# A change to a kernel

A Trainium2 kernel in raw Bass. Each change is traced through the code before it is run; then its result is given, and at the end why.

## The inputs

From the reference program:

~~~python
kernel_name = 'mk_perceiver_d2_seqx_r8_f1fff7'
~~~

The reference program's inputs, by name, type and shape:

~~~text
x: float32 [2, 128, 256]
ctx_2048: float32 [2, 2048, 256]
mask_BxS2_bk0: bool [2, 2048]
L0_attn_A_log: float32 [256, 16]
L0_attn_D: float32 [256]
L0_attn_W_xproj: float32 [288, 256]
L0_ffn_W: float32 [256, 256]
L0_ffn_bias: float32 [256]
L0_ffn_rw1: float32 [64, 256]
L0_ffn_rb1: float32 [64]
L0_ffn_rw2: float32 [32, 64]
L0_ffn_rb2: float32 [32]
L0_ffn_A: float32 [16, 16, 256]
L0_ffn_B: float32 [16, 256, 16]
L0_ffn_gates: float32 [16]
L1_attn_Wq: float32 [256, 2048]
L1_attn_bq: float32 [2048]
L1_attn_Wc: float32 [256, 1]
L1_attn_bc: float32 [1]
L1_attn_Wk: float32 [256, 128]
L1_attn_bk: float32 [128]
L1_attn_Wv: float32 [256, 128]
L1_attn_bv: float32 [128]
L1_attn_Wlk: float32 [256, 2048]
L1_attn_blk: float32 [2048]
L1_attn_Wlv: float32 [256, 2048]
L1_attn_blv: float32 [2048]
L1_attn_qn_w: float32 [128]
L1_attn_kn_w: float32 [128]
L1_attn_sink_k: float32 [16, 128]
L1_attn_sink_v: float32 [16, 128]
L1_attn_Wo: float32 [2048, 256]
L1_attn_bo: float32 [256]
L1_ffn_W1: float32 [8, 256, 512]
L1_ffn_b1: float32 [8, 512]
L1_ffn_W2: float32 [8, 512, 512]
L1_ffn_b2: float32 [8, 512]
L1_ffn_W3: float32 [8, 512, 256]
L1_ffn_b3: float32 [8, 256]
L1_ffn_Wg: float32 [256, 8]
L1_ffn_bg: float32 [8]
~~~

## The kernel

This version passes the check below. Parts that the changes do not touch are left out, as marked.

~~~python
import math
from contextlib import ExitStack
import numpy as np
import concourse.bass as bass
from concourse import mybir
F32 = mybir.dt.float32
F32R = mybir.dt.float32r
BF16 = mybir.dt.bfloat16
U32 = mybir.dt.uint32
U8 = mybir.dt.uint8
ALU = mybir.AluOpType
ACT = mybir.ActivationFunctionType
X_AXIS = mybir.AxisListType.X
P = 128
NB = 2
D = 256
KD = D // P
KEYS = 2048
NCH = KEYS // P
H0, HD0 = 16, 16
HPG = 4
NHG = H0 // HPG
NG = NB * NHG
HALF_K = KEYS // 2
REP = 12
PARTS = 6
QROWS = PARTS * HD0
SROWS = QROWS + 2
VW = 32
MASKED0 = -10000.0
HIDE = -1.0e30
NS = 16
MAX_AT = [0, 0, 1, 2, 3, 4, 4, 5, 6, 7, 8, 8, 9, 10, 11, 12]
SPREAD_AT = [(5, c) for c in range(8, 15)] + [(6, c) for c in (0, 1, *range(4, 11))]
NE0, RANK, HID0 = 16, 16, 64
NH, HD, BLK, NC = 16, 128, 16, 8
SW = P + NC + 1
ROPE = 64
HALF = ROPE // 2
PROJECTIONS = ([(0, j, n) for j in range(2) for n in range(4)] + [(0, 2, 0), (0, 2, 1)]
               + [(1, j, n) for j in range(2) for n in range(4)] + [(0, 2, 2), (0, 2, 3)] + [(1, 2, n) for n in range(4)])
NE, FF = 8, 512
MF = FF // P
W1, W2, W3 = KD * FF, MF * FF, MF * D
RAW = 4
def view(region, start, words, dtype=F32):
    part = region[:, start:start + words]
    return part if dtype == F32 else part.bitcast(dtype)
def perceiver_program(nc, io, out):
    ctx = ExitStack()
    sems = {}
    with ctx:
        def sb(name, shape, dt=F32):
            return ctx.enter_context(nc.sbuf_tensor(name, shape, dt))
        def S(name):
            if name not in sems:
                sems[name] = ctx.enter_context(nc.semaphore(name))
            return sems[name]
        with nc.sbuf_tensor("reg_a", [P, 16384], F32) as reg_a, nc.sbuf_tensor("reg_b", [P, 26112], F32) as reg_b:
            pass
        part_a = sb("part_a", [P, 16384], F32R)
        part_b = sb("part_b", [P, 26112], F32R)
        ctxT = reg_a[:, 0:8192].rearrange("p (b h k) -> p b h k", b=NB, h=KD)
        ctxN = reg_a[:, 8192:16384].rearrange("p (b c d) -> p b c d", b=NB, c=NCH)
        kS = [view(reg_b, 4096 * i, 4096, BF16).rearrange("p (j k) -> p j k", j=HPG) for i in range(3)]
        ctxK = reg_a[:, 0:8192].rearrange("p (b j k) -> p b j k", b=NB, j=HPG)
        part_at = [((reg_b, 12288), (reg_b, 14336), (reg_b, 16384)), ((reg_a, 0), (reg_a, 2048), (reg_b, 18432))]
        ks3 = [[view(r, a, 2048, BF16).rearrange("p (j k) -> p j k", j=HPG) for r, a in ats] for ats in part_at]
        va = [reg_b[:, 20480 + 2048 * i:20480 + 2048 * (i + 1)].rearrange("p (c j w) -> p c j w", c=NCH, j=HPG)
              for i in range(2)]
        pT = [reg_b[:, 24576 + 512 * i:24576 + 512 * (i + 1)] for i in range(3)]
        bc_row = [reg_b[:, a:a + 4096].rearrange("p (n l) -> p n l", n=2 * NS) for a in (12288, 0)]
# ... lines 73 to 77 left out
        p3 = [reg_b[:, 16384 + 2048 * b:16384 + 2048 * (b + 1)] for b in range(NB)]
        p3T = [reg_b[:, 20480 + 2048 * b:20480 + 2048 * (b + 1)].rearrange("p (c q) -> p c q", c=NCH)
               for b in range(NB)]
        roped = reg_b[:, 16384:18432].rearrange("p (h d) -> p h d", h=NH)
# ... lines 82 to 91 left out
        def weights_of(region, at, gap):
            one = region[:, at:at + W1].rearrange("p (k n) -> p k n", k=KD)
            two = region[:, at + gap * W1:at + gap * W1 + W2].rearrange("p (k n) -> p k n", k=MF)
            three = region[:, at + gap * (W1 + W2):at + gap * (W1 + W2) + W3].rearrange("p (k n) -> p k n", k=MF)
            return one, two, three
# ... lines 97 to 144 left out
        rec = [sb(f"rec{b}", [P, H0]) for b in range(NB)]
        o_sb = sb("o_sb", [P, P])
        wx = sb("wx", [P, KD, D + 3 * 2 * NS])
        a_log = sb("a_log", [P, KD, NS])
# ... lines 149 to 202 left out
        ps = ctx.enter_context(nc.psum_tensor("ps", [P, 8, 512], F32))
        score_a = [ps[:, 0:2, :], ps[:, 2:4, :]]
        score_b = [ps[:, 4, :], ps[:, 5, :]]
        def bank(b, i, cols=512):
            return ps[:, 4 * b + i, 0:cols]
        side = ps[:, 6, 256:512]
        def bankb(i):
            return ps[:, i, :].bitcast(BF16)
        block = ctx.enter_context(nc.Block())
        @block.sync
        def _(sp):
            def load(dst, src, name):
                sp.dma_start(dst, src).then_inc(S(name), 16)
# ... lines 216 to 221 left out
            for i in range(3):
                load(kS[i][QROWS:SROWS, :, :], io["ones"].rearrange("r (j k) -> r j k", j=HPG), "ones_in")
            for g in range(NG):
                b, hg = divmod(g, NHG)
                if g >= 3:
                    sp.wait_ge(S("pv_done"), NCH * (g - 2))
                for part, at in enumerate(((0, 3, 5), (1, 4), (2,))):
                    sp.wait_ge(S(f"k{part + 1}_done"), 2 * (b + 1))
                    for t in at:
                        for half in range(2):
                            row = 32 * hg + HD0 * half
                            sp.dma_start(kS[g % 3][HD0 * t:HD0 * (t + 1), :, HALF_K * half:HALF_K * (half + 1)],
                                         ks3[b][part][row:row + HD0, :, :]).then_inc(S(f"kS_in{g % 3}"), 16)
                if g == 0:
                    load(ctxN[:, 0, :, :], io["ctx"][0].rearrange("(c p) d -> p c d", p=P), "ctxN_in0")
# ... lines 237 to 311 left out
        def _(pool):
            def inv_sqrt(t, b):
                pool.wait_ge(S(f"ln_var{b}"), t + 1)
                pool.tensor_tensor(rstd[b][:, :], var_eps[b][:, :], neg_half, ALU.pow).then_inc(S(f"ln_rstd{b}"), 1)
# ... lines 316 to 324 left out
            def state_input(b, h):
                pool.wait_ge(S("dtx_done"), b + 1)
                pool.wait_ge(S("bc_sb"), (8, 20)[b])
                pool.tensor_tensor(state[b][:, h], tmp[b][:, h * P:(h + 1) * P].unsqueeze(1).to_broadcast([P, NS, P]),
                                   bc_row[b][:, 0:NS, :], ALU.mult).then_inc(S("dbx_done"), 1)
            def decay_exponent(h):
                pool.wait_ge(S("ea_done"), 1)
                pool.wait_ge(S("kS_in1"), 16 * REP * 3)
                pool.wait_ge(S("dtx_done"), 1)
                pool.tensor_tensor(decay[0][:, h], dt[0][:, P * h:P * (h + 1)].unsqueeze(1).to_broadcast([P, NS, P]),
                                   ea[:, h, :].unsqueeze(2).to_broadcast([P, NS, P]), ALU.mult)\
                    .then_inc(S("dta_done"), 1)
            for g in range(NG):
                b, hg = divmod(g, NHG)
                if hg == 0:
                    pool.wait_ge(S(f"ctxN_in{b}"), 16)
# ... lines 341 to 359 left out
            def rotated_inv_rms(b, j):
                pool.wait_ge(S("ms_done"), 2 * b + j + 1)
                pool.tensor_tensor(rms[b][:, 16 + 32 * j:32 + 32 * j], rms[b][:, 32 * j:16 + 32 * j],
                                   neg_half.to_broadcast([P, NH]), ALU.pow).then_inc(S("qkrstd_done"), 1)
            def compressed_inv_rms(b):
                pool.wait_ge(S("cms_done"), b + 1)
                pool.tensor_tensor(comp[b][0:NC, 40:41], comp[b][0:NC, 39:40], neg_half[0:NC, :], ALU.pow)\
                    .then_inc(S("crstd_done"), 1)
            def compressed_values(b):
                pool.wait_ge(S("x_done1"), 4)
                pool.wait_ge(S("qkrstd_done"), (2, 4)[b])
                pool.tensor_copy(cvs[32 * b:32 * b + NC, :, :],
                                 ckv[b][:, HD:2 * HD].unsqueeze(1).to_broadcast([NC, NH, HD])).then_inc(S("cvs_done"), 1)
# ... lines 373 to 383 left out
            def round_weights(e, i, name):
                pool.tensor_copy(high[e % 2][i], raw[e % RAW][i]).then_inc(S(name), 1)
# ... lines 386 to 402 left out
        def _(sc):
            steps = [0]
            def link(ins):
                steps[0] += 1
                ins.then_inc(S("act_step"), 1)
                sc.wait_ge(S("act_step"), steps[0])
            def transposed_x(t, b):
                sc.wait_ge(S(f"xT_ps{b}"), t)
                src = side if (t, b) == (1, 0) else bank(b, 0, D)
                sc.copy(xT[b], src.rearrange("p (k q) -> p k q", k=KD)).then_inc(S(f"xT_sb{b}"), 1)
            def key_part1(n):
                b, pair = divmod(n, 2)
                if b == 1:
                    sc.wait_ge(S("k3_done"), 2)
                sc.wait_ge(S(f"ctxK_in{n}"), 16)
                sc.copy(ks3[b][0][:, 2 * pair:2 * pair + 2, :], ctxK[:, b, 2 * pair:2 * pair + 2, :])\
                    .then_inc(S("k1_done"), 1)
            def key_part2(n):
                b, pair = divmod(n, 2)
                sc.wait_ge(S("kres_done"), n + 1)
                sc.copy(ks3[b][1][:, 2 * pair:2 * pair + 2, :], ctxK[:, b, 2 * pair:2 * pair + 2, :])\
                    .then_inc(S("k2_done"), 1)
            key_part1(0)
# ... lines 426 to 428 left out
            for b in range(NB):
                sc.wait_ge(S("qT_ps"), b + 1)
                for i in range(2):
                    sc.copy(qT[b][0:QROWS, 8 * i:8 * i + 8, :],
                            bankb(2 * b + i)[0:QROWS, :].rearrange("p (h q) -> p h q", h=8))\
                        .then_inc(S("qT_sb"), 1)
            def max_rows(g):
                b, hg = divmod(g, NHG)
                sc.wait_ge(S("nmT_ready"), g + 1)
                sc.copy(qT[b][QROWS:SROWS, HPG * hg:HPG * (hg + 1), :],
                        bankb(6)[0:2, 0:HPG * P].rearrange("p (j q) -> p j q", j=HPG)).then_inc(S("nm_rows"), 1)
            key_part1(2)
            key_part1(3)
            def weigh_masked(b):
                sc.wait_ge(S("e_arg"), b + 1)
                sc.activation(e_val[b][:, :], e_arg[b][:, :], ACT.Exp).then_inc(S("e_val"), 1)
            def copy_z(b):
                sc.wait_ge(S("z_ready"), b + 1)
                sc.copy(dt[b][:, :], (side, bank(1, 1, D))[b]).then_inc(S("z_sb"), 1)
            def softplus_exp(b):
                sc.wait_ge(S("z_abs"), b + 1)
                link(sc.activation(tmp[b][:, :], tmp[b][:, :], ACT.Exp, scale=-1.0))
            def softplus_log(b):
                sc.activation(tmp[b][:, :], tmp[b][:, :], ACT.Ln, bias=1.0).then_inc(S("log_done"), 1)
            def bc_copy(b, i):
                sc.wait_ge(S("bc_ps"), 16 * b + i + 1)
                rows = (2, 4)[b]
                src = side if b == 0 else bank(1, 2 + i % 2)
                sc.copy(bc_row[b][:, rows * i:rows * (i + 1), :], src.rearrange("p (n l) -> p n l", n=rows))\
                    .then_inc(S("bc_sb"), 1)
            def decay_exp(b, h):
                sc.wait_ge(S("dta_done"), KD * b + h + 1)
                sc.activation(decay[b][:, h], decay[b][:, h], ACT.Exp, scale=-1.0).then_inc(S("decay_done"), 1)
            def hidden_exp(b):
                sc.wait_ge(S("hid_lin"), b + 1)
                sc.activation(tmp2[b][0:HID0, 0:P], tmp[b][0:HID0, 0:P], ACT.Exp, scale=-1.0)\
                    .then_inc(S("hid_exp"), 1)
            def gap_exp(b):
                sc.wait_ge(S("gap_done"), b + 1)
                sc.activation(small[b][:, 1:2], small[b][:, 0:1], ACT.Exp).then_inc(S("gap_exp"), 1)
            def wxaT(b):
                sc.wait_ge(S("wxaT_ps"), b + 1)
                sc.copy(tmp2[b][:, :], bank(b, 0, D)).then_inc(S("wxaT_sb"), 1)
            def exp3(b):
                sc.wait_ge(S("m3_done"), b + 1)
                sc.activation(p3[b].rearrange("p (i k) -> p i k", i=4), ps[:, 4 * b:4 * b + 4, :], ACT.Exp,
                              bias=m3[b][:, 1:2], scale=1.0 / 16.0, accum_out=m3[b][:, 2:3])\
                    .then_inc(S("p3_done"), 1)
            def p3_columns(b, i):
                sc.wait_ge(S("p3T_ps"), 4 * b + i + 1)
                sc.copy(p3T[b][:, 4 * i:4 * i + 4, :],
                        bank(b, i).rearrange("p (c q) -> p c q", c=4)).then_inc(S("p3T_sb"), 1)
            def state_rates():
                sc.wait_ge(S("ssm_in"), 32)
                sc.activation(ea[:, :, :], a_log[:, :, :], ACT.Exp).then_inc(S("ea_done"), 1)
            beside = {(3, 9): [(state_rates,)], (4, 1): [(weigh_masked, 0)], (4, 10): [(transposed_x, 1, 0)],
                      (4, 12): [(copy_z, 0)], (5, 0): [(softplus_exp, 0)], (5, 1): [(softplus_log, 0)], (6, 2): [(decay_exp, 0, 0)],
                      (6, 6): [(decay_exp, 0, 1)],
                      (7, 11): [(transposed_x, 2, 0)], (7, 13): [(hidden_exp, 0)]}
            for i, (g, c) in enumerate(SPREAD_AT):
                beside.setdefault((g, c + 1), []).append((bc_copy, 0, i))
            max_rows(0)
            for g in range(NG):
                for c in range(NCH):
                    n = NCH * g + c
                    if (g, c) in beside:
                        for step in beside[g, c]:
                            step[0](*step[1:])
                    if g >= 1 and c == 3:
                        sc.wait_ge(S("oT_ready"), g)
                        pb, pg = divmod(g - 1, NHG)
                        sc.copy(o_all[pb][:, pg], ps[:, 6, 0:2 * P].rearrange("p (u j w) -> p u j w", u=2, j=HPG))\
                            .then_inc(S("o_all"), 1)
                    sc.wait_ge(S("score_b"), n + 1)
                    if n >= 3:
                        sc.wait_ge(S("pv_done"), n - 2)
                    sc.activation(pT[n % 3], score_b[n % 2], ACT.Exp).then_inc(S("exp_done"), 1)
                if g + 1 < NG:
                    max_rows(g + 1)
                sc.wait_ge(S("pv_done"), NCH * (g + 1))
                sc.copy(o_sb[:, :], ps[:, 7, 0:P]).then_inc(S("o_sb"), 1)
            sc.wait_ge(S("oT_ready"), NG)
            sc.copy(o_all[1][:, NHG - 1], ps[:, 6, 0:2 * P].rearrange("p (u j w) -> p u j w", u=2, j=HPG))\
                .then_inc(S("o_all"), 1)
            def projected(b, j, quarters=range(4)):
                for n in quarters:
                    sc.wait_ge(S("proj_ps"), PROJECTIONS.index((b, j, n)) + 1)
                    sc.copy((qf, kf, lv)[j][b][:, 4 * n:4 * n + 4, 0:HD],
                            bank(b, n % 2).rearrange("p (h d) -> p h d", h=4)).then_inc(S("proj_sb"), 1)
            def square(b, j):
                sc.wait_ge(S("proj_sb"), PROJECTIONS.index((b, j, 3)) + 1)
                if j == 1:
                    sc.wait_ge(S("q_roped"), b + 1)
                elif b > 0:
                    sc.wait_ge(S("k_roped"), b)
                sc.activation(squares, (qf, kf)[j][b][:, :, 0:HD], ACT.Square).then_inc(S("sq_done"), 1)
            def rotated_columns(b, j):
                for i in range(4):
                    sc.wait_ge(S("qkT_ps"), 8 * b + 4 * j + i + 1)
                    sc.copy((qf, kf)[j][b][:, 4 * i:4 * i + 4, 0:HD],
                            bank(b, 2 + i % 2).rearrange("p (h d) -> p h d", h=4)).then_inc(S("qkT_sb"), 1)
            def block_exp(b):
                sc.wait_ge(S("c_shift"), b + 1)
                sc.activation(ckr[b][0:1, :], ckr[b][0:1, :], ACT.Exp).then_inc(S("c_exp"), 1)
            def block_columns(b):
                sc.wait_ge(S("entT_ps"), b + 1)
                sc.copy(comp[b][:, 0:2 * NC], bank(b, 2, 2 * NC)).then_inc(S("entT_sb"), 1)
            def key_tail(b):
                sc.wait_ge(S("ckT_ps"), b + 1)
                sc.copy(comp[b][:, 16:16 + NC], bank(b, 3, NC)).then_inc(S("ckT_sb"), 1)
                sc.wait_ge(S("ckT_sb"), b + 1)
                sc.copy(kf[b][:, :, HD:HD + NC], comp[b][:, 16:16 + NC].unsqueeze(1).to_broadcast([P, NH, NC]))\
                    .then_inc(S("kT_tail"), 1)
                sc.copy(kf[b][:, :, HD + NC:SW], sinkT.unsqueeze(2)).then_inc(S("kT_tail"), 1)
            def weights(n):
                g, b = divmod(n, NB)
                sc.wait_ge(S("nb_done"), n + 1)
                for j in range(HPG):
                    s = ps[:, 4 * b + j // 2, 256 * (j % 2):256 * (j % 2) + SW]
                    scale = rms[b][:, 16 + HPG * g + j:17 + HPG * g + j]
                    sc.activation(pr[b][:, j, 0:P], s[:, 0:P], ACT.Exp, bias=att[b][:, 8 + j:9 + j],
                                  scale=scale, accum_out=att[b][:, 16 + j:17 + j]).then_inc(S("pr_exp"), 1)
                    sc.activation(pr[b][:, j, P:SW], s[:, P:SW], ACT.Exp, bias=att[b][:, 12 + j:13 + j],
                                  scale=scale, accum_out=att[b][:, 20 + j:21 + j]).then_inc(S("pr_exp"), 1)
# ... lines 553 to 606 left out
            def weight_columns(n):
                b = n % NB
                sc.wait_ge(S("prT_ps"), n + 1)
                sc.copy(prT[b], bank(b, 2).rearrange("p (j q) -> p j q", j=HPG)).then_inc(S("prT_sb"), 1)
                sc.copy(pcT[b][32 * b:32 * b + NC + 1, :, :],
                        bank(b, 3)[0:NC + 1, :].rearrange("p (j q) -> p j q", j=HPG)).then_inc(S("prT_sb"), 1)
            for n in range(NB * NHG):
# ... lines 614 to 622 left out
            def hidden(e, layer):
                for m in range(MF):
                    n = MF * e + m + 1
                    sc.wait_ge(S(f"h{layer + 1}_ps"), n)
                    sc.activation(hid[layer][:, m, :], ps[:, 2 + m, 0:NB * P], ACT.Gelu,
                                  bias=(b1, b2)[layer][:, e, m:m + 1]).then_inc(S(f"h{layer + 1}_sb"), 1)
                    sc.wait_ge(S(f"h{layer + 1}_sb"), n)
                    sc.copy(hid_high[layer][:, m, :], hid[layer][:, m, :]).then_inc(S(f"h{layer + 1}_high"), 1)
            for e in range(NE):
                hidden(e, 0)
                if e + 1 < NE:
                    if e >= 1:
                        sc.wait_ge(S("h2_ps"), MF * e)
                    sc.wait_ge(S(f"expert_in{(e + 1) % RAW}"), 48 * ((e + 1) // RAW + 1))
                    sc.copy(high[(e + 1) % 2][1], raw[(e + 1) % RAW][1]).then_inc(S("w2_high"), 1)
                hidden(e, 1)
                if e == 0:
                    sc.wait_ge(S("combT_ps"), 1)
                    sc.copy(combT, ps[0:NE, 0, 0:NB * P]).then_inc(S("combT_sb"), 1)
        @block.tensor
        def _(pe):
            def x_to_columns(t, b):
                pe.wait_ge(S(f"xn_done{b}"), t + 1)
                dst = side if (t, b) == (1, 0) else bank(b, 0, D)
                for k in range(KD):
                    mm = pe.transpose(dst[:, k * P:(k + 1) * P], xn[b][:, k * P:(k + 1) * P], ident)
                mm.then_inc(S(f"xT_ps{b}"), 1)
            pe.wait_ge(S("const_in"), 32)
            for b in range(NB):
# ... lines 652 to 655 left out
                mm.then_inc(S("qT_ps"), 1)
            def scores_for_max(g, part):
                b, hg = divmod(g, NHG)
                j, quarter = divmod(part, 4)
                m = 8 * g + part // 2
                i = part % 2
                if part == 0:
                    pe.wait_ge(S(f"kS_in{g % 3}"), 16 * REP * (g // 3 + 1))
                    pe.wait_ge(S("qT_sb"), 4)
                if m >= 2 and i == 0:
                    pe.wait_ge(S("max_done"), m - 1)
                q = qT[b][0:QROWS, HPG * hg + j, :]
                k = kS[g % 3][0:QROWS, j, 512 * quarter:512 * (quarter + 1)]
                if quarter < 3:
                    mm = pe.matmul(score_a[m % 2][:, i, :], q, k, start=True, stop=True)
                else:
                    pe.matmul(score_a[m % 2][:, i, 0:384], q, k[:, 0:384], start=True, stop=True)
                    pe.matmul(score_a[m % 2][:, i, 384:512], q, k[:, 384:512], start=True, stop=False)
                    mm = pe.matmul(score_a[m % 2][:, i, 384:512], identb, hide_q, start=False, stop=True)
                if i == 1:
                    mm.then_inc(S("score_a"), 1)
            def max_to_rows(g):
                b, hg = divmod(g, NHG)
                pe.wait_ge(S("nm_done"), g + 1)
                if g >= 2:
                    pe.wait_ge(S("o_all"), g - 1)
                for j in range(HPG):
                    mm = pe.transpose(bankb(6)[0:2, P * j:P * (j + 1)], nm[b][:, HPG * hg + j, :], identb)
                mm.then_inc(S("nmT_ready"), 1)
            def scores_shifted(g, c):
                b, hg = divmod(g, NHG)
                n = NCH * g + c
                if c == 0:
                    pe.wait_ge(S("nm_rows"), g + 1)
                    pe.wait_ge(S("ones_in"), 48)
                if n >= 2:
                    pe.wait_ge(S("exp_done"), n - 1)
                last = c == NCH - 1
                for j in range(HPG):
                    cols = score_b[n % 2][:, P * j:P * (j + 1)]
                    if last:
                        pe.matmul(cols, identb, hide_k, start=True, stop=False)
                    mm = pe.matmul(cols, kS[g % 3][0:SROWS, j, P * c:P * (c + 1)], qT[b][0:SROWS, HPG * hg + j, :],
                                   start=not last, stop=True)
                mm.then_inc(S("score_b"), 1)
            def values(g, c):
                n = NCH * g + c
                if c == 0:
                    pe.wait_ge(S("va_ready"), g + 1)
                    pe.wait_ge(S("ones_set"), 3)
                    if g >= 1:
                        pe.wait_ge(S("o_sb"), g)
                pe.wait_ge(S("exp_done"), n + 1)
                for j in range(HPG):
                    mm = pe.matmul(ps[VW * j:VW * (j + 1), 7, 0:P], va[g % 2][:, c, j, :], pT[n % 3][:, P * j:P * (j + 1)],
                                   start=c == 0, stop=c == NCH - 1)
                mm.then_inc(S("pv_done"), 1)
            def outputs_to_rows(g):
                pe.wait_ge(S("o_sb"), g + 1)
                if g + 1 < NG:
                    pe.wait_ge(S("nm_rows"), g + 2)
                pe.transpose(ps[:, 6, 0:P], o_sb[:, :], ident)
                pe.matmul(ps[:, 6, P:2 * P], later, va[g % 2][:, NCH - 1].rearrange("p j w -> p (j w)"),
                          start=True, stop=True).then_inc(S("oT_ready"), 1)
            def step_sizes(b):
                pe.wait_ge(S("ssm_in"), 32)
                pe.wait_ge(S(f"xT_sb{b}"), 1)
                z = (side, bank(1, 1, D))[b]
                for h in range(KD):
                    for k in range(KD):
                        mm = pe.matmul(z[:, P * h:P * (h + 1)], wx[:, k, P * h:P * (h + 1)], xT[b][:, k, :],
                                       start=k == 0, stop=k == KD - 1)
                mm.then_inc(S("z_ready"), 1)
            def state_maps(b):
                pe.wait_ge(S("z_sb"), b + 1)
                bc = (side[0:96, 0:P], ps[0:96, 5, 256:256 + P])[b]
                for k in range(KD):
                    mm = pe.matmul(bc, wx[:, k, D:D + 3 * 2 * NS], xT[b][:, k, :],
                                   start=k == 0, stop=k == KD - 1)
                mm.then_inc(S("bc_rows"), 1)
            def spread(b, i):
                pe.wait_ge(S("bc_split"), b + 1)
                if b == 0 and i >= 1:
                    pe.wait_ge(S("bc_sb"), i)
                if b == 1 and i >= 2:
                    pe.wait_ge(S("bc_sb"), 16 + i - 1)
                rows = (2, 4)[b]
                dst = side if b == 0 else bank(1, 2 + i % 2)
                for r in range(rows):
                    n = rows * i + r
# ... lines 746 to 748 left out
            def sum_states(b, h):
                pe.wait_ge(S("hc_done"), KD * b + h + 1)
                for n in range(NS):
                    mm = pe.matmul(bank(b, 0)[:, P * h:P * (h + 1)], state[b][:, h, n, :], ident, start=n == 0, stop=n == NS - 1)
                if h == KD - 1:
                    mm.then_inc(S("y_ps"), 1)
            def lora_products(b):
                pe.wait_ge(S("lora_in"), 128)
                pe.wait_ge(S(f"xT_sb{b}"), 2)
                for k in range(KD):
                    mm = pe.matmul(bank(b, 1)[0:HID0, 0:P], rw1[:, k, :], xT[b][:, k, :], start=k == 0, stop=k == KD - 1)
                mm.then_inc(S("hid_ps"), 1)
                for k in range(KD):
                    mm = pe.matmul(bank(b, 2, D), xT[b][:, k, :], w_lora[:, k, D:2 * D], start=k == 0, stop=k == KD - 1)
                mm.then_inc(S("xa_ps"), 1)
            def lora_logits(b):
                pe.wait_ge(S("hid_sb"), b + 1)
                pe.matmul(bank(b, 3)[:, 0:NE0], tmp[b][0:HID0, P:2 * P], rw2[:, :], start=True, stop=True)\
                    .then_inc(S("logit_ps"), 1)
                for k in range(KD):
                    pe.matmul(bank(b, 1, D), xT[b][:, k, :], w_lora[:, k, 0:D], start=k == 0, stop=False)
            def lora_columns(b):
                pe.wait_ge(S("wxa_done"), b + 1)
                for k in range(KD):
                    mm = pe.transpose(bank(b, 0)[:, k * P:(k + 1) * P], tmp[b][:, k * P:(k + 1) * P], ident)
                mm.then_inc(S("wxaT_ps"), 1)
            def lora_up(b):
                pe.wait_ge(S("wxaT_sb"), b + 1)
                for k in range(KD):
                    mm = pe.matmul(bank(b, 1, D), tmp2[b][:, k * P:(k + 1) * P], w_up[:, k, :], start=False,
                                   stop=k == KD - 1)
                mm.then_inc(S("lora_ps"), 1)
            def scores3(b, part):
                if part == 0:
                    pe.wait_ge(S("mask_row"), 2)
                    pe.wait_ge(S(f"xT_sb{b}"), 3)
                    pe.wait_ge(S(f"x_done{b}"), 3)
                    pe.wait_ge(S(f"ctxT_in{b}"), 16)
                for i in range(2 * part, 2 * part + 2):
                    for k in range(KD):
                        pe.matmul(bank(b, i), xT[b][:, k, :], ctxT[:, b, k, 512 * i:512 * (i + 1)],
                                  start=k == 0, stop=False)
                    mm = pe.matmul(bank(b, i), onesb[0:1, :], mask_row[0:1, KEYS * b + 512 * i:KEYS * b + 512 * (i + 1)],
                                   start=False, stop=True)
                if part == 1:
                    mm.then_inc(S("s3_ps"), 1)
            def p3_to_columns(b):
                pe.wait_ge(S("p3_done"), b + 1)
                for i in range(4):
                    for c in range(4):
                        mm = pe.transpose(bank(b, i)[:, P * c:P * (c + 1)],
                                          p3[b][:, P * (4 * i + c):P * (4 * i + c + 1)], ident)
                    mm.then_inc(S("p3T_ps"), 1)
            def outputs3(b):
                for c in range(NCH):
                    if c % 4 == 0:
                        pe.wait_ge(S("p3T_sb"), 4 * b + c // 4 + 1)
                    mm = pe.matmul(bank(b, 0, D), p3T[b][:, c, :], ctxN[:, b, c, :], start=c == 0, stop=c == NCH - 1)
                mm.then_inc(S("o3_ps"), 1)
            def misc_read(name, count):
                pe.wait_ge(S(name), count)
            beside = {(4, 9): [(misc_read, "o_all", 4), (x_to_columns, 1, 0)], (4, 11): [(step_sizes, 0)],
                      (5, 4): [(misc_read, "o_all", 5), (state_maps, 0)], (6, 4): [(misc_read, "o_all", 6)],
                      (7, 0): [(sum_states, 0, 0)], (7, 4): [(sum_states, 0, 1)], (7, 9): [(x_to_columns, 2, 0)],
                      (7, 11): [(lora_products, 0)], (7, 15): [(lora_logits, 0)]}
            for i, at in enumerate(SPREAD_AT):
                beside.setdefault(at, []).append((spread, 0, i))
            read_before_rows = {5: ("z_sb", 1), 6: ("bc_sb", 7), 7: ("bc_sb", 16)}
            read_before_outputs = {5: ("bc_sb", 9)}
            for part in range(16):
                scores_for_max(0, part)
            max_to_rows(0)
            for g in range(NG):
                for c in range(NCH):
                    scores_shifted(g, c)
                    if c == NCH - 1 and g + 1 < NG:
                        if g + 1 in read_before_rows:
                            misc_read(*read_before_rows[g + 1])
                        max_to_rows(g + 1)
                    if c > 0:
                        values(g, c - 1)
                    if c == 2 and g >= 1:
                        if g - 1 in read_before_outputs:
                            misc_read(*read_before_outputs[g - 1])
                        outputs_to_rows(g - 1)
                    if g + 1 < NG:
                        for part in range(16):
                            if MAX_AT[part] == c:
                                scores_for_max(g + 1, part)
                    if (g, c) in beside:
                        for step in beside[g, c]:
                            step[0](*step[1:])
                values(g, NCH - 1)
            outputs_to_rows(NG - 1)
            def projection(b, j, quarters=range(4)):
                pe.wait_ge(S(f"xT_sb{b}"), 4)
                pe.wait_ge(S(f"wqkv_in{j}"), 64)
                for n in quarters:
                    at = PROJECTIONS.index((b, j, n))
                    before = [i for i in range(at) if PROJECTIONS[i][0] == b and PROJECTIONS[i][2] % 2 == n % 2]
                    if before:
                        pe.wait_ge(S("proj_sb"), before[-1] + 1)
                    pe.matmul(bank(b, n % 2), onesb[32 * j:32 * j + 3, :], bias3[32 * j:32 * j + 3, 512 * n:512 * (n + 1)],
                              start=True, stop=False)
                    for i in range(KD):
                        mm = pe.matmul(bank(b, n % 2), xT[b][:, i, :], w_qkv[:, j, i, 512 * n:512 * (n + 1)],
                                       start=False, stop=i == KD - 1)
                    mm.then_inc(S("proj_ps"), 1)
            def rotated_to_columns(b, j):
                pe.wait_ge(S(("q_roped", "k_roped")[j]), b + 1)
                for i in range(4):
                    if i >= 2 or j == 1:
                        pe.wait_ge(S("qkT_sb"), 8 * b + 4 * j + i - 1)
                    for c in range(4):
                        mm = pe.transpose(bank(b, 2 + i % 2)[:, P * c:P * (c + 1)], roped[:, 4 * i + c, :], ident)
                    mm.then_inc(S("qkT_ps"), 1)
            def block_scores(b):
                pe.wait_ge(S("tab_in"), 224)
                pe.wait_ge(S(f"xT_sb{b}"), 4)
                for k in range(KD):
                    mm = pe.matmul(bank(b, 2)[0:1, 0:P], w_c[:, k:k + 1], xT[b][:, k, :], start=k == 0, stop=k == KD - 1)
                mm.then_inc(S("c_ps"), 1)
            def block_column(b):
                pe.wait_ge(S("c_soft"), b + 1)
                pe.matmul(bank(b, 3)[:, 0:1], ckr[b][0:1, :], ident[0:1, 0:1], start=True, stop=True)\
                    .then_inc(S("ccol_ps"), 1)
            def block_entries(b):
                pe.wait_ge(S("in_blk"), b + 1)
                for k in range(KD):
                    mm = pe.matmul(bank(b, 2)[:, NC * k:NC * (k + 1)], xn[b][:, P * k:P * (k + 1)],
                                   comp[b][:, 24:24 + NC], start=True, stop=True)
                mm.then_inc(S("entT_ps"), 1)
            def compressed(b):
                pe.wait_ge(S("entT_sb"), b + 1)
                for k in range(KD):
                    mm = pe.matmul(bank(b, 3)[0:NC, 0:2 * HD], comp[b][:, NC * k:NC * (k + 1)], wkv[:, k, :],
                                   start=k == 0, stop=k == KD - 1)
                mm.then_inc(S("ckv_ps"), 1)
            def compressed_key_columns(b):
                pe.wait_ge(S("ck_roped"), b + 1)
                pe.wait_ge(S("qkT_sb"), (8, 12)[b])
                pe.transpose(bank(b, 3)[:, 0:NC], ckr[b][:, :], ident[0:NC, 0:NC]).then_inc(S("ckT_ps"), 1)
            def scores4(n):
                g, b = divmod(n, NB)
                if g >= 1:
                    pe.wait_ge(S("pr_exp"), 8 * (n - NB + 1))
                for j in range(HPG):
                    h = HPG * g + j
                    s = ps[:, 4 * b + j // 2, 256 * (j % 2):256 * (j % 2) + SW]
                    pe.matmul(s, qf[b][:, h, :], kf[b][:, h, :], start=True, stop=False)
                    mm = pe.matmul(s, identb, hide_s, start=False, stop=True)
                mm.then_inc(S("s4_ps"), 1)
# ... lines 901 to 961 left out
            def weights_to_columns(n):
                g, b = divmod(n, NB)
                pe.wait_ge(S("pr_norm"), 2 * (n + 1))
                if g >= 1:
                    pe.wait_ge(S("mT_sb"), n - NB + 1)
                for j in range(HPG):
                    pe.transpose(bank(b, 2)[:, P * j:P * (j + 1)], pr[b][:, j, 0:P], ident)
                for j in range(HPG):
                    mm = pe.transpose(bank(b, 3)[0:NC + 1, P * j:P * (j + 1)], pr[b][:, j, P:SW], ident)
                mm.then_inc(S("prT_ps"), 1)
            def mix_values(n):
                g, b = divmod(n, NB)
                pe.wait_ge(S("prT_sb"), 2 * (n + 1))
                for j in range(HPG):
                    h = HPG * g + j
                    pe.matmul(bank(b, 3)[:, P * j:P * (j + 1)], lv[b][:, h, :], prT[b][:, j, :], start=True, stop=False)
                    mm = pe.matmul(bank(b, 3)[:, P * j:P * (j + 1)], cvs[32 * b:32 * b + NC + 1, h, :],
                                   pcT[b][32 * b:32 * b + NC + 1, j, :], start=False, stop=True)
                mm.then_inc(S("mT_ps"), 1)
            def attention_out(b, heads):
                for h in heads:
                    if h == 0:
                        pe.wait_ge(S("wo_in"), 16)
                        pe.wait_ge(S("pr_exp"), 8 * (NB * (NHG - 1) + b + 1))
                    if h % HPG == 0:
                        pe.wait_ge(S("mT_sb"), NB * (h // HPG) + b + 1)
                    mm = pe.matmul(bank(b, 0, D), qf[b][:, h, :], w_o[:, h, :], start=h == 0, stop=h == NH - 1)
                if h == NH - 1:
                    mm.then_inc(S("o4_ps"), 1)
            for n in range(NB * NHG):
                if n + 2 < NB * NHG:
                    scores4(n + 2)
                else:
                    attention_out(n % NB, range(0, NH - 2 * HPG))
                weights_to_columns(n)
# ... lines 997 to 1011 left out
            def products(out, terms, lower_done=None, done=0):
                terms = list(terms)
                for i, (left, right) in enumerate(terms):
                    if lower_done:
                        pe.wait_ge(S(lower_done), done + i + 1)
                    for u, v in ((0, 0), (1, 0), (0, 1)):
                        mm = pe.matmul(out, left[u], right[v], start=(i, u, v) == (0, 0, 0),
                                       stop=(i, u, v) == (len(terms) - 1, 0, 1))
                return mm
            def hidden1(e):
                w = high[e % 2][0], low[e % 2][0]
                pe.wait_ge(S("w_low"), 3 * e + 1)
                for m in range(MF):
                    if e >= 1:
                        pe.wait_ge(S("h2_sb"), MF * (e - 1) + m + 1)
                    elif m == MF - 1:
                        pe.wait_ge(S("g_shift"), NB)
                    products(ps[:, 2 + m, 0:NB * P],
                             (([part[:, k, P * m:P * (m + 1)] for part in w], (x_high[:, k, :], x_low[:, k, :]))
                              for k in range(KD))).then_inc(S("h1_ps"), 1)
            def hidden2(e):
                w = high[e % 2][1], low[e % 2][1]
                h = hid_high[0], hid_low[0]
                pe.wait_ge(S("w_low"), 3 * e + 2)
                for m in range(MF):
                    pe.wait_ge(S("h1_sb"), MF * e + m + 1)
                    products(ps[:, 2 + m, 0:NB * P],
                             (([part[:, k, P * m:P * (m + 1)] for part in w], [part[:, k, :] for part in h])
                              for k in range(MF)), "h1_low", MF * e).then_inc(S("h2_ps"), 1)
            def expert_out(e):
                w = high[e % 2][2], low[e % 2][2]
                h = hid_high[1], hid_low[1]
                pe.wait_ge(S("w_low"), 3 * e + 3)
                for b in range(NB):
                    if e >= 1:
                        pe.wait_ge(S("eo_added"), NB * (e - 1) + b + 1)
                    products(ps[:, 6 + b, 0:D],
                             (([part[:, k, P * b:P * (b + 1)] for part in h], [part[:, k, :] for part in w])
                              for k in range(MF)), "h2_low", MF * e).then_inc(S("eo_ps"), 1)
# ... lines 1051 to 1069 left out
        def _(ve):
            steps = [0]
            def link(ins):
                steps[0] += 1
                ins.then_inc(S("dve_step"), 1)
                ve.wait_ge(S("dve_step"), steps[0])
            def ln_stats(t, b):
                if t > 0:
                    ve.wait_ge(S(f"x_done{b}"), t)
                link(ve.bn_stats(stats[b][:, :], x[b][:, :]))
                link(ve.bn_aggr(mean_var[b][:, :], stats[b][:, :]))
                ve.tensor_scalar(var_eps[b][:, :], mean_var[b][:, 1:2], 1e-5, None, ALU.add)\
                    .then_inc(S(f"ln_var{b}"), 1)
            def ln_apply(t, b):
                ve.wait_ge(S(f"ln_rstd{b}"), t + 1)
                ve.tensor_scalar(xn[b][:, :], x[b][:, :], mean_var[b][:, 0:1], rstd[b][:, :],
                                 ALU.subtract, ALU.mult).then_inc(S(f"xn_done{b}"), 1)
            def layer_norm(t):
                for b in range(NB):
                    ln_stats(t, b)
                for b in range(NB):
                    ln_apply(t, b)
            ve.wait_ge(S("x_in"), 32)
            layer_norm(0)
            def key_residue(n):
                b, pair = divmod(n, 2)
                ve.wait_ge(S("k1_done"), n + 1)
                keys = ctxK[:, b, 2 * pair:2 * pair + 2, :]
                ve.tensor_tensor(keys, keys, ks3[b][0][:, 2 * pair:2 * pair + 2, :], ALU.subtract)\
                    .then_inc(S("kres_done"), 1)
            def key_part3(n):
                b, pair = divmod(n, 2)
                ve.wait_ge(S("k2_done"), n + 1)
                ve.wait_ge(S("kres_done"), n + 1)
                ve.tensor_tensor(ks3[b][2][:, 2 * pair:2 * pair + 2, :], ctxK[:, b, 2 * pair:2 * pair + 2, :],
                                 ks3[b][1][:, 2 * pair:2 * pair + 2, :], ALU.subtract).then_inc(S("k3_done"), 1)
            def key_part2(n):
                b, pair = divmod(n, 2)
                ve.wait_ge(S("kres_done"), n + 1)
                ve.tensor_copy(ks3[b][1][:, 2 * pair:2 * pair + 2, :], ctxK[:, b, 2 * pair:2 * pair + 2, :])\
                    .then_inc(S("k2_done"), 1)
            def split_queries(b):
                ve.wait_ge(S(f"xn_done{b}"), 1)
                q = tmp[b][:, :].rearrange("p (h d) -> p h d", h=H0)
                r = tmp2[b][:, :].rearrange("p (h d) -> p h d", h=H0)
                link(ve.tensor_scalar(tmp[b][:, :], xn[b][:, :], 1.0 / math.sqrt(HD0), None, ALU.mult))
                link(ve.tensor_copy(q_split[b][:, :, 0:3, :], q.unsqueeze(2).to_broadcast([P, H0, 3, HD0])))
                link(ve.tensor_tensor(r, q, q_split[b][:, :, 0, :], ALU.subtract))
                link(ve.tensor_copy(q_split[b][:, :, 3:5, :], r.unsqueeze(2).to_broadcast([P, H0, 2, HD0])))
                ve.tensor_tensor(q_split[b][:, :, 5, :], r, q_split[b][:, :, 3, :], ALU.subtract)\
                    .then_inc(S("q_split"), 1)
            def masked_weight(b):
                link(ve.tensor_tensor(e_arg[b][:, :], nm[b][:, :, 0], nm[b][:, :, 1], ALU.add))
                ve.tensor_scalar(e_arg[b][:, :], e_arg[b][:, :], MASKED0, 80.0, ALU.add, ALU.min)\
                    .then_inc(S("e_arg"), 1)
# ... lines 1125 to 1136 left out
            def step_magnitude(b):
                ve.wait_ge(S("z_sb"), b + 1)
                ve.scalar_tensor_tensor(tmp[b][:, :], dt[b][:, :], -1.0, dt[b][:, :], ALU.mult, ALU.max)\
                    .then_inc(S("z_abs"), 1)
            def step_and_input(b):
                ve.wait_ge(S("log_done"), b + 1)
                link(ve.scalar_tensor_tensor(dt[b][:, :], dt[b][:, :], 0.0, tmp[b][:, :], ALU.max, ALU.add))
                ve.wait_ge(S(f"xT_sb{b}"), 1)
                ve.tensor_tensor(tmp[b][:, :].rearrange("p (k l) -> p k l", k=KD),
                                 dt[b][:, :].rearrange("p (k l) -> p k l", k=KD), xT[b], ALU.mult)\
                    .then_inc(S("dtx_done"), 1)
# ... lines 1148 to 1160 left out
            def decay_exponent(b, h):
                ve.wait_ge(S("ea_done"), 1)
                ve.wait_ge(S("dtx_done"), b + 1)
                ve.tensor_tensor(decay[b][:, h], dt[b][:, P * h:P * (h + 1)].unsqueeze(1).to_broadcast([P, NS, P]),
                                 ea[:, h, :].unsqueeze(2).to_broadcast([P, NS, P]), ALU.mult)\
                    .then_inc(S("dta_done"), 1)
            def scan(b, h):
                ve.wait_ge(S("decay_done"), KD * b + h + 1)
                link(ve.memset(decay[b][:, h, :, 0:1], 0.0))
                ve.wait_ge(S("dbx_done"), KD * b + h + 1)
                link(ve.tensor_tensor_scan(state[b][:, h].rearrange("p n l -> p (n l)"),
                                           decay[b][:, h].rearrange("p n l -> p (n l)"),
                                           state[b][:, h].rearrange("p n l -> p (n l)"), 0.0, ALU.mult, ALU.add))
            def read_states(b, h):
                ve.wait_ge(S("bc_sb"), (16, 24)[b])
                ve.tensor_tensor(state[b][:, h], state[b][:, h], bc_row[b][:, NS:2 * NS, :], ALU.mult)\
                    .then_inc(S("hc_done"), 1)
            def add_states(b):
                ve.wait_ge(S("lora_in"), 128)
                ve.wait_ge(S("dta_done"), KD * (b + 1))
                link(ve.tensor_tensor(tmp2[b][:, :], xn[b][:, :], d_row, ALU.mult))
                link(ve.tensor_tensor(x[b][:, :], x[b][:, :], tmp2[b][:, :], ALU.add))
                ve.wait_ge(S("y_ps"), b + 1)
                ve.tensor_tensor(x[b][:, :], bank(b, 0, D), x[b][:, :], ALU.add)\
                    .then_inc(S(f"x_done{b}"), 1)
# ... lines 1186 to 1196 left out
            def lora_top(b):
                ve.wait_ge(S("logit_ps"), b + 1)
                link(ve.tensor_tensor(logit[b][:, :], bank(b, 3, NE0), rb2[:, :], ALU.add))
                link(ve.tensor_tensor(logit[b][:, :], logit[b][:, :], gates[:, :], ALU.add))
                link(ve.max(top8[b][:, :], logit[b][:, :]))
                ve.tensor_tensor(small[b][:, 0:1], top8[b][:, 1:2], top8[b][:, 0:1], ALU.subtract)\
                    .then_inc(S("gap_done"), 1)
                link(ve.max_index(idx8[b][:, :], top8[b][:, :], logit[b][:, :]))
                link(ve.tensor_copy(idxf[b][:, :], idx8[b][:, :]))
# ... lines 1206 to 1218 left out
            def lora_add(b):
                ve.wait_ge(S("mask_in"), 32)
                link(ve.tensor_tensor(x[b][:, :], x[b][:, :], bias0, ALU.add))
                ve.wait_ge(S("lora_ps"), b + 1)
                ve.tensor_tensor(x[b][:, :], bank(b, 1, D), x[b][:, :], ALU.add).then_inc(S(f"x_done{b}"), 1)
            def key_mask():
                ve.wait_ge(S("mask_in"), 32)
                ve.tensor_scalar(mask_row[0:1, :], mask8.bitcast(U8), 16.0e30, -16.0e30, ALU.mult, ALU.add)\
                    .then_inc(S("mask_row"), 2)
            def max3(b):
                ve.wait_ge(S("s3_ps"), b + 1)
                link(ve.reduce_max(m3[b][:, 0:1], ps[:, 4 * b:4 * b + 4, :].rearrange("p i k -> p (i k)"), X_AXIS))
                ve.tensor_scalar(m3[b][:, 1:2], m3[b][:, 0:1], -1.0 / 16.0, None, ALU.mult).then_inc(S("m3_done"), 1)
            def add3(b):
                ve.wait_ge(S("p3_done"), b + 1)
                link(ve.reciprocal(m3[b][:, 3:4], m3[b][:, 2:3]))
                link(ve.tensor_scalar(m3[b][:, 3:4], m3[b][:, 0:1], -8.0e30, m3[b][:, 3:4], ALU.is_gt, ALU.mult))
                ve.wait_ge(S("o3_ps"), b + 1)
                ve.scalar_tensor_tensor(x[b][:, :], bank(b, 0, D), m3[b][:, 3:4], x[b][:, :], ALU.mult, ALU.add)\
                    .then_inc(S(f"x_done{b}"), 1)
# ... lines 1239 to 1250 left out
            def block_scores(b):
                ve.wait_ge(S("c_ps"), b + 1)
                row = ckr[b][0:1, :]
                row3 = row.rearrange("p (c r) -> p c r", c=NC)
                mxb = comp[b][0:1, 120:128]
                link(ve.tensor_scalar(row, bank(b, 2)[0:1, 0:P], b_c, None, ALU.add))
                link(ve.reduce_max(mxb, row3, X_AXIS))
                ve.tensor_tensor(row3, row3, mxb.unsqueeze(2).to_broadcast([1, NC, BLK]), ALU.subtract)\
                    .then_inc(S("c_shift"), 1)
            def block_softmax(b):
                row3 = ckr[b][0:1, :].rearrange("p (c r) -> p c r", c=NC)
                mxb = comp[b][0:1, 120:128]
                ve.wait_ge(S("c_exp"), b + 1)
                link(ve.reduce_sum(mxb, row3, X_AXIS))
                link(ve.reciprocal(mxb, mxb))
                ve.tensor_tensor(row3, row3, mxb.unsqueeze(2).to_broadcast([1, NC, BLK]), ALU.mult)\
                    .then_inc(S("c_soft"), 1)
            def block_map(b):
                ve.wait_ge(S("ccol_ps"), b + 1)
                ve.tensor_scalar(comp[b][:, 24:24 + NC], in_block, bank(b, 3)[:, 0:1], None, ALU.mult)\
                    .then_inc(S("in_blk"), 1)
# ... lines 1272 to 1317 left out
            def rope_q(b):
                rope(b, 0, qf[b], "q", "q_roped")
                link(ve.tensor_scalar(rms[b][:, 16:32], rms[b][:, 16:32], 1.0 / math.sqrt(HD), None, ALU.mult))
            def rope_k(b, meanwhile):
                rope(b, 1, kf[b][:, :, 0:HD], "k", "k_roped", meanwhile)
# ... lines 1323 to 1428 left out
            def mixed(n):
                g, b = divmod(n, NB)
                ve.wait_ge(S("mT_ps"), n + 1)
                ve.tensor_copy(qf[b][:, HPG * g:HPG * (g + 1), :],
                               bank(b, 3).rearrange("p (j q) -> p j q", j=HPG)).then_inc(S("mT_sb"), 1)
            def lower_weights(e, i):
                ve.wait_ge(S(("w13_high", "w2_high", "w13_high")[i]), (2 * e + 1, e + 1, 2 * e + 2)[i])
                ve.tensor_tensor(low[e % 2][i], raw[e % RAW][i], high[e % 2][i], ALU.subtract).then_inc(S("w_low"), 1)
# ... lines 1437 to 1480 left out
            def lower_hidden(e, layer):
                for m in range(MF):
                    ve.wait_ge(S(f"h{layer + 1}_high"), MF * e + m + 1)
                    ve.tensor_tensor(hid_low[layer][:, m, :], hid[layer][:, m, :], hid_high[layer][:, m, :],
                                     ALU.subtract).then_inc(S(f"h{layer + 1}_low"), 1)
            def add_expert(e):
                for b in range(NB):
                    ve.wait_ge(S("eo_ps"), NB * e + b + 1)
                    if e >= 1:
                        ve.wait_ge(S("eo_added"), NB * (e - 1) + b + 1)
                    ve.scalar_tensor_tensor(x[b][:, :], ps[:, 6 + b, 0:D], comb[b][:, e:e + 1], x[b][:, :],
                                            ALU.mult, ALU.add).then_inc(S("eo_added"), 1)
# ... lines 1493 to 1539 left out
def kernel(**inputs):
# ... lines 1541 to 1543 left out
    T = np.transpose
# ... lines 1545 to 1567 left out
    io = {n[3:]: nc.dram_tensor(n, v.shape, mybir.dt.from_np(v.dtype), kind="ExternalInput").ap()
          for n, v in arrays.items()}
    out = nc.dram_tensor("out", (NB, P, D), F32, kind="ExternalOutput").ap()
# ... lines 1571 to 1573 left out
~~~

## The check

Each version is built for the chip and then run in the instruction-level simulator with its race detector on. The run must end, and the outputs must be finite and agree with the reference within bounds. A version can fail by a data race, a semaphore race, a deadlock, NaN or inf, wrong values, a read of memory that it has not written, or a refusal by the build. The simulator fills memory that was never written with NaN and refuses most reads of bytes that still belong to an earlier tile.

## Change 1, to the kernel above

~~~diff
--- before.py
+++ after.py
@@ -30,7 +30,8 @@
 MASKED0 = -10000.0
 HIDE = -1.0e30
 NS = 16
-MAX_AT = [0, 0, 1, 2, 3, 4, 4, 5, 6, 7, 8, 8, 9, 10, 11, 12]
+MAX_AT = [(-1, 2), (0, 2), (1, 3), (2, 2), (3, 2), (4, 3), (5, 2)]
+FIRST_AT = [(3, 3), (4, 3), (5, 4), (6, 4), (7, 2)]
 SPREAD_AT = [(5, c) for c in range(8, 15)] + [(6, c) for c in (0, 1, *range(4, 11))]
 NE0, RANK, HID0 = 16, 16, 64
 NH, HD, BLK, NC = 16, 128, 16, 8
@@ -487,6 +488,9 @@
                       (7, 11): [(transposed_x, 2, 0)], (7, 13): [(hidden_exp, 0)]}
             for i, (g, c) in enumerate(SPREAD_AT):
                 beside.setdefault((g, c + 1), []).append((bc_copy, 0, i))
+            def unnormalised(g):
+                sc.wait_ge(S("pv_done"), NCH * (g + 1))
+                sc.copy(o_sb[:, :], ps[:, 7, 0:P]).then_inc(S("o_sb"), 1)
             max_rows(0)
             for g in range(NG):
                 for c in range(NCH):
@@ -494,19 +498,20 @@
                     if (g, c) in beside:
                         for step in beside[g, c]:
                             step[0](*step[1:])
-                    if g >= 1 and c == 3:
+                    if g >= 1 and c == 2:
+                        unnormalised(g - 1)
+                    if g >= 1 and c == 5:
                         sc.wait_ge(S("oT_ready"), g)
                         pb, pg = divmod(g - 1, NHG)
                         sc.copy(o_all[pb][:, pg], ps[:, 6, 0:2 * P].rearrange("p (u j w) -> p u j w", u=2, j=HPG))\
                             .then_inc(S("o_all"), 1)
+                    if c == NCH - 1 and g + 1 < NG:
+                        max_rows(g + 1)
                     sc.wait_ge(S("score_b"), n + 1)
                     if n >= 3:
                         sc.wait_ge(S("pv_done"), n - 2)
                     sc.activation(pT[n % 3], score_b[n % 2], ACT.Exp).then_inc(S("exp_done"), 1)
-                if g + 1 < NG:
-                    max_rows(g + 1)
-                sc.wait_ge(S("pv_done"), NCH * (g + 1))
-                sc.copy(o_sb[:, :], ps[:, 7, 0:P]).then_inc(S("o_sb"), 1)
+            unnormalised(NG - 1)
             sc.wait_ge(S("oT_ready"), NG)
             sc.copy(o_all[1][:, NHG - 1], ps[:, 6, 0:2 * P].rearrange("p (u j w) -> p u j w", u=2, j=HPG))\
                 .then_inc(S("o_all"), 1)
@@ -815,30 +820,44 @@
                 beside.setdefault(at, []).append((spread, 0, i))
             read_before_rows = {5: ("z_sb", 1), 6: ("bc_sb", 7), 7: ("bc_sb", 16)}
             read_before_outputs = {5: ("bc_sb", 9)}
+            parts_at = {}
+            for nxt in range(1, NG):
+                part = 0
+                for pair, count in FIRST_AT if nxt == 1 else MAX_AT:
+                    g, k = divmod(8 * (nxt - 1) + pair, 8)
+                    parts_at.setdefault((g, k), []).extend((nxt, part + i) for i in range(count))
+                    part += count
+            def side_work(g, c):
+                for step in beside.get((g, c), ()):
+                    step[0](*step[1:])
             for part in range(16):
                 scores_for_max(0, part)
             max_to_rows(0)
             for g in range(NG):
-                for c in range(NCH):
+                for k in range(NCH // 2):
+                    c = 2 * k
                     scores_shifted(g, c)
-                    if c == NCH - 1 and g + 1 < NG:
+                    side_work(g, c)
+                    scores_shifted(g, c + 1)
+                    if k == NCH // 2 - 1 and g + 1 < NG:
                         if g + 1 in read_before_rows:
                             misc_read(*read_before_rows[g + 1])
                         max_to_rows(g + 1)
-                    if c > 0:
+                    if k > 0:
+                        values(g, c - 2)
                         values(g, c - 1)
-                    if c == 2 and g >= 1:
+                    elif g > 0:
+                        values(g - 1, NCH - 2)
+                        values(g - 1, NCH - 1)
+                    if k == 1 and g >= 1:
                         if g - 1 in read_before_outputs:
                             misc_read(*read_before_outputs[g - 1])
                         outputs_to_rows(g - 1)
-                    if g + 1 < NG:
-                        for part in range(16):
-                            if MAX_AT[part] == c:
-                                scores_for_max(g + 1, part)
-                    if (g, c) in beside:
-                        for step in beside[g, c]:
-                            step[0](*step[1:])
-                values(g, NCH - 1)
+                    for nxt, part in parts_at.get((g, k), ()):
+                        scores_for_max(nxt, part)
+                    side_work(g, c + 1)
+            values(NG - 1, NCH - 2)
+            values(NG - 1, NCH - 1)
             outputs_to_rows(NG - 1)
             def projection(b, j, quarters=range(4)):
                 pe.wait_ge(S(f"xT_sb{b}"), 4)
~~~

### Trace

**1. The diff, hunk by hunk.**
- Constants: `MAX_AT` becomes (pair, count) entries and `FIRST_AT` is new. Both place `scores_for_max` (PSUM banks 0-3, `score_a`, `max_done`, `kS_in*`).
- ScalarE helper `unnormalised(g)`: waits `pv_done`, reads bank 7, writes `o_sb`.
- ScalarE loop: `unnormalised(g-1)` at c == 2, the `o_all` copy (bank 6) moves from c == 3 to c == 5, and `max_rows(g+1)` moves before the exp of c == 15. The last `unnormalised` follows the loop.
- TensorE tables: `parts_at` and `side_work` are new.
- TensorE loop: chunks go in pairs k. Scores of 2k and 2k+1 come first, then values of 2k-2 and 2k-1. Values 14 and 15 move into the next group. Side work of an even c sits between the two score sets, and that of an odd c at the end of the pair.

**2. Part counts.** `MAX_AT` gives 2+2+3+2+2+3+2 = 16 and `FIRST_AT` gives 3+3+4+4+2 = 16. For nxt = 2, pair -1 gives 8·1-1 = 7, so (g, k) = (0, 7). For nxt = 7 the last parts fall at (6, 5). All parts of g+1 are issued by k = 5, before `max_to_rows(g + 1)` at k = 7. Every part is covered once and in order.

**3. Early key read.** Can parts 0-1 of group g+2 at (g, 7) wait for a load that cannot start? The load of g' = g+2 needs `pv_done` >= 16(g'-2) = 16g. Values (g-1, 15) are issued at (g, 0), so the count arrives in time. The read itself is covered by `pe.wait_ge(S(f"kS_in{g % 3}"), 16 * REP * (g // 3 + 1))`.

**4. pT ring and score_b.** First trip, g = 0, k = 0: scores 0 and 1 need no exp. Exps 0, 1 and 2 need no `pv_done`. At k = 1, scores 2 need `exp_done` 1 and scores 3 need 2; then values 0 and 1 follow. Exp 3 needs `pv_done` 1, supplied by values 0. In a middle trip, exp 2k needs values up to 2k-3, issued in the pair before. Exp 2k+1 needs values 2k-2, which follow scores 2k+1; those need only exp 2k-1. No cycle arises, and slot n%3 is rewritten only after values n-3.

**5. Bank 7 and o_sb across groups.** Values (g-1, 14) and (g-1, 15) are issued at (g, 0). ScalarE then runs exps (g, 0) and (g, 1), and at c = 2 waits for `pv_done` 16g. Values (g, 0) at k = 1 wait for `o_sb` >= g, which that copy posts. The write to bank 7 is ordered after the read. `outputs_to_rows(g-1)` waits for the same count. On the last trip, values (7, 14) and (7, 15) precede the final `unnormalised(7)`, whose `pv_done` 128 is met.

**6. max_rows moved before exp 15.** It waits for `nmT_ready` g+2. TensorE issues `max_to_rows(g+1)` after scores 15, which need exp 13 only. The transpose waits for `o_all` >= g, posted at c = 5 of group g. No cycle is visible there. The vector lines that post `nm_done` are left out, so the vector side of `nm_done` is not judged.

**7. Bank 6 in group 4.** The TensorE side work at (4, 9) waits for `o_all` 4, posted at ScalarE (4, 5), before it writes `side`. `step_sizes` at (4, 11) waits for `xT_sb0` 1, posted at ScalarE (4, 10). `max_to_rows(5)` follows `misc_read` of `z_sb` 1. Each write is held behind the earlier read.

**8. Bank 6 in group 5.** TensorE at (5, 4), between scores 4 and 5, waits for `o_all` >= 5. ScalarE posts 5 at c = 5. Before that it needs exp 4 (scores 4 issued, values 1 issued at k = 1) and `oT_ready` 5 from `outputs_to_rows(4)` at k = 1. `beside` has no ScalarE entry at (5, 5), because `SPREAD_AT` starts at (5, 8) and its copies start at (5, 9). This wait is met.

**9. Spreads of group 5.** Spread 0 is at (5, 8) and `bc_copy` 0 at (5, 9). Spread 2, between scores 10 and 11, waits for `bc_sb` 2, posted at ScalarE (5, 10) ahead of exp 10. Spread 6 at (5, 14) waits for `bc_sb` 6, posted at (5, 14). `misc_read` of `bc_sb` 7 is met at (5, 15), where `beside` runs before `max_rows`. These all proceed.

**10. Start of group 6.** Spread 7 is at (6, 0) and spread 8 at (6, 1); their copies are at (6, 1) and (6, 2). `outputs_to_rows(5)` waits for `bc_sb` 9, posted by copy 8 at (6, 2). It then issues and posts `oT_ready` 6.

**11. Group 6, c = 4 and 5.** Does the moved `o_all` copy still come before what needs it? The TensorE list at (6, 4) is `[(misc_read, "o_all", 6)]`, to which the loop over `SPREAD_AT` appends `(spread, 0, 9)`: entries 0-6 are (5, 8..14), 7 and 8 are (6, 0) and (6, 1), and 9 is (6, 4). So TensorE waits for `o_all` >= 6 before it issues spread 9.
ScalarE posts the sixth `o_all` only in group 6 at `if g >= 1 and c == 5`. `beside.setdefault((g, c + 1), []).append((bc_copy, 0, i))` puts `bc_copy(0, 9)` at (6, 5), and the loop body runs `beside[g, c]` before the c == 5 branch. That copy begins with `sc.wait_ge(S("bc_ps"), 16 * b + i + 1)`, which is `bc_ps` >= 10.

**12. Can either wait be met otherwise?** The increment inside `spread` is in the omitted lines. The printed waits, i + 1 per copy and `bc_sb` >= i per spread, fit one increment per spread, so spreads 0-8 give 9. Spread 9 would give the tenth, and it stands behind the `o_all` wait. `o_all` is 5 after group 5, and no other printed line posts it. TensorE waits for ScalarE's `o_all` and ScalarE waits for TensorE's `bc_ps`. In the old code the copy ran at (6, 3), ahead of both. The cycle depends on no timing.

**13. Remaining places.** After group 6, (7, 0) writes bank 0 through `sum_states`. `max_to_rows(7)` has already waited for `nm_done` 8, so the maxima of banks 0-3 are finished. The guards on `va` reuse are in lines left out and are not judged.

**14. Weighing.** The visible bank 6 and bank 7 accesses keep their orders up to (6, 4), and no earlier race was found. The cycle of steps 11-12 occurs on every schedule. The forecast is a hang in group 6, with TensorE on `o_all` 6 and ScalarE on `bc_ps` 10.

Verdict before the run: it deadlocks (chance of passing: 3 in 100).

### Result

The version deadlocked.

~~~text
DeadlockException: Deadlock detected!
simulate(): machine quiescent with 55 timeline(s) still parked — deadlock:
  core 0 I-113: parked on SemWait { wait: SyncWait { sync_type: semaphore, id: 116, ant_name: Some("pv_done"), wait_mode: sem_ge_imm, wait_value: Some(16), wait_reg: None }, receive_overhead_ns: 0 }
  core 0 I-1728: parked on SemWait { wait: SyncWait { sync_type: semaphore, id: 223, ant_name: Some("nm_done"), wait_mode: sem_ge_imm, wait_value: Some(2), wait_reg: None }, receive_overhead_ns: 29 }
  core 0 I-303: parked on SemWait { wait: SyncWait { sync_type: semaphore, id: 150, ant_name: Some("oT_ready"), wait_mode: sem_ge_imm, wait_value: Some(1), wait_reg: None }, receive_overhead_ns: 35 }
[cut]
~~~

## Trying a fix

The message, cut after three of 55 parked timelines, shows `nm_done` >= 2: `max_to_rows(1)` on TensorE, issued at pair k = 7 of group 0. The waits for `pv_done` 16 and `oT_ready` 1 likely follow from it: values (0, 15) stand behind it. `FIRST_AT` ends with (7, 2), so parts 14 and 15 of group 1 are issued at (0, 7), but after `max_to_rows(1)`. The second `nm_done` cannot come before those maxima, so TensorE waits for its own later work; step 2 overlooked this. A repair must end `FIRST_AT` by pair 6; shifting its pairs down by one keeps the loop order. The cycle of steps 11 and 12 lies behind it: the `o_all` copy must precede `bc_copy(0, 9)`, so c == 4.

~~~diff
--- before.py
+++ after.py
@@ -32,5 +32,5 @@
 NS = 16
 MAX_AT = [(-1, 2), (0, 2), (1, 3), (2, 2), (3, 2), (4, 3), (5, 2)]
-FIRST_AT = [(3, 3), (4, 3), (5, 4), (6, 4), (7, 2)]
+FIRST_AT = [(2, 3), (3, 3), (4, 4), (5, 4), (6, 2)]
 SPREAD_AT = [(5, c) for c in range(8, 15)] + [(6, c) for c in (0, 1, *range(4, 11))]
 NE0, RANK, HID0 = 16, 16, 64
@@ -501,5 +501,5 @@
                     if g >= 1 and c == 2:
                         unnormalised(g - 1)
-                    if g >= 1 and c == 5:
+                    if g >= 1 and c == 4:
                         sc.wait_ge(S("oT_ready"), g)
                         pb, pg = divmod(g - 1, NHG)
~~~

The shifted counts still sum to 16, and all parts of group 1 precede `max_to_rows(1)`. At c == 4 ScalarE needs exp 3, values 0 and `outputs_to_rows(g - 1)`, all supplied by pair 1, so `o_all` 6 comes before TensorE needs it at (6, 4). Bank 6 keeps its order. The remaining risk is the vector loop, which is left out: its waits between maxima might meet the new part order in a later cycle. Chance of passing: 80 in 100.

The patched version passed the check.

The pass confirms that the shifted `FIRST_AT` and the copy at `c == 4` work together; neither hunk was run alone. The `o_all` hunk acts only where `g >= 1`, so it is the `FIRST_AT` hunk that lets group 0 end. The need for the `o_all` hunk is unproven, and its cycle rests on the unprinted increment in `spread`. That the second `nm_done` follows the maxima of parts 14 and 15 is inferred, because the vector lines that post it are left out; the parked wait and the pass agree with it. The word "must" before the run was too strict for both hunks: by the printed order, the parts of pair 7 could instead be issued before `max_to_rows(g + 1)`, and the copy could instead precede the `beside` work at `c == 5` (neither was run). The patch cures the deadlock. It gives up some placement: parts of group 1 start one pair earlier, and ScalarE waits for `oT_ready` before exp 4. The patched version was not run on a chip.

## Why change 1 failed

An engine passes its waits in program order, so work that a wait depends on must not stand behind it on the same engine. Before the change, `MAX_AT` ended at chunk 12 and `max_to_rows(g + 1)` came at chunk 15, in every group that has a next one. A chip would hang too: the Trainium skill's page "Debugging Trainium Hangs" lists unsatisfiable semaphore waits as a cause (not run).

The trace in hindsight. The forecast outcome was right, but by a wrong cause: the run stops in group 0, far before the group 6 cycle of steps 11-12.
Step 2 is false in "All parts of g+1 are issued by k = 5". That holds for `MAX_AT` but not for `FIRST_AT`.
Step 6, "No cycle is visible there", is false for g = 0, where parts 14 and 15 stand behind the wait for `nm_done` 2.
Step 12's "no other printed line posts it" is inexact: the copy after the loop posts `o_all` too, but too late to end that cycle.
Step 14's "a hang in group 6" should be group 0; "occurs on every schedule" fails too, since the run never gets that far.
The cycle of steps 11-12, which rests partly on the unprinted `bc_ps` increment, is likely real but was never reached. In the patched version the `o_all` copy at `c == 4` comes before `bc_copy` 9 at (6, 5), so that cycle is gone.

To carry over. When work is rescheduled through tables, expand every table, the first-trip one included, and check that each entry is issued before the same engine's wait that depends on its result, also inside one loop trip.
